# A change to a kernel

A Trainium2 kernel in Tile for eight cores. Each change is traced through the code before it is run; then its result is given, and at the end why.

## The inputs

From the reference program:

~~~python
kernel_name = 'mk_adaln_d1_jaxref_r8_1b26e7'
~~~

The reference program's inputs, by name, type and shape, before any split over the cores:

~~~text
L0_attn_x: bfloat16 [8, 1024, 128]
L0_attn_ln1_w: bfloat16 [6, 128]
L0_attn_ln1_b: bfloat16 [6, 128]
L0_attn_wq: bfloat16 [6, 128, 128]
L0_attn_wk: bfloat16 [6, 128, 128]
L0_attn_wv: bfloat16 [6, 128, 128]
L0_attn_wo: bfloat16 [6, 128, 128]
L0_attn_bo: bfloat16 [6, 128]
L0_attn_ln2_w: bfloat16 [6, 128]
L0_attn_ln2_b: bfloat16 [6, 128]
L0_attn_w1: bfloat16 [6, 128, 512]
L0_attn_w2: bfloat16 [6, 512, 128]
L0_ffn_w_gate: bfloat16 [352, 128]
L0_ffn_w_up: bfloat16 [352, 128]
L0_ffn_w_down: bfloat16 [128, 352]
L0_c: bfloat16 [8, 128]
L0_wmod: bfloat16 [128, 768]
~~~

## The kernel

This version passes the check below.

~~~python
from types import SimpleNamespace
import numpy as np
from concourse import mybir
F32 = mybir.dt.float32
F16 = mybir.dt.float16
BF16 = mybir.dt.bfloat16
I32 = mybir.dt.int32
F32R = mybir.dt.float32r
I16 = mybir.dt.int16
AF = mybir.ActivationFunctionType
OP = mybir.AluOpType
AX = mybir.AxisListType
ALL = ("core_a", "core_b", "hbm")
DEPTH = 6
LN_EPS = 1e-5
CHUNKS = ((0, 2), (2, 2), (4, 2), (6, 2))
STAGGER = 4000
X0_V = (0,)
NORM_V = (1, 4)
GLU_V = ()
WARM = 12
HX_G = (0, 1, 4)
GX_G = (1, 3, 4)
GM_G = (1, 4)
NB_G = (0, 1)
LIMIT = 66.0
def input_shard_spec():
    return {"L0_attn_x": (ALL, None, None), "L0_c": (ALL, None)}
def _consts():
    ident = np.eye(128, dtype=np.float32)
    mask = np.kron(np.eye(8, dtype=np.float32), np.ones((16, 16), np.float32))
    c32 = np.concatenate([ident, mask], axis=1)
    cen = ident - np.float32(1.0 / 128.0)
    c16 = np.concatenate([ident, cen], axis=1).astype(np.float16)
    return c32, c16
def kernel(tc, ins, outs):
    nc = tc.nc
    V, S, G, T = nc.vector, nc.scalar, nc.gpsimd, nc.tensor
    ET = mybir.EngineType
    out = outs[0]
    x_in, c_in = ins["L0_attn_x"], ins["L0_c"]
    c32_np, c16_np = _consts()
    c32_d = nc.inline_tensor(c32_np, name="c32")
    c16_d = nc.inline_tensor(c16_np, name="c16")
    with (
        tc.sbuf_pool(name="const", bufs=1) as cp,
        tc.sbuf_pool(name="work", bufs=2) as wp,
        tc.sbuf_pool(name="wq", bufs=1) as wp1,
        tc.sbuf_pool(name="small", bufs=4) as sp,
        tc.psum_pool(name="res", bufs=1) as rp,
        tc.psum_pool(name="tp", bufs=2) as tpp,
        tc.psum_pool(name="gp", bufs=1) as gpp,
        tc.psum_pool(name="mm", bufs=3) as mp,
    ):
        def mm(out_, lhsT, rhs, start=True, stop=True):
            T.matmul(out_, lhsT, rhs, start=start, stop=stop, skip_group_check=True)
        c32 = cp.tile([128, 256], F32, name="c32s")
        c16 = cp.tile([128, 256], F16, name="c16s")
        x0 = cp.tile([128, 8, 128], BF16, name="x0")
        rows = cp.tile([30, 128], BF16, name="rows")
        wqkv = cp.tile([128, DEPTH, 3, 128], BF16, name="wqkv")
        wo_b = cp.tile([128, DEPTH, 128], BF16, name="wo_b")
        w1 = cp.tile([128, DEPTH, 512], BF16, name="w1")
        w2 = cp.tile([128, DEPTH, 4, 128], BF16, name="w2")
        wmod = cp.tile([128, 768], BF16, name="wmod")
        wf_b = cp.tile([128, 1120], BF16, name="wf_b")
        xv = x_in[0].rearrange("(p j) d -> p j d", p=128)
        crow = cp.tile([1, 128], BF16, name="crow")
        def lw(n, l0, l1):
            return ins["L0_attn_" + n][l0:l1].rearrange("l p d -> p l d")
        S.dma_start(out=crow[:], in_=c_in[:, :])
        S.dma_start(out=wmod[:, 0:256], in_=ins["L0_wmod"][:, 0:256])
        S.preload_act_table_set("natural_log_exp_and_others")
        S.dma_start(out=c16[:], in_=c16_d[:, :])
        S.dma_start(out=wmod[:, 256:768], in_=ins["L0_wmod"][:, 256:768])
        for i, n in enumerate(("ln1_w", "ln1_b", "ln2_w", "ln2_b", "bo")):
            G.dma_start(out=rows[6 * i:6 * i + 6, :], in_=ins["L0_attn_" + n][:, :])
        nc.sync.dma_start(out=x0[:, 0:4], in_=xv[:, 0:4])
        nc.sync.dma_start(out=x0[:, 4:8], in_=xv[:, 4:8])
        nc.sync.dma_start(out=c32[:], in_=c32_d[:, :])
        for i, n in ((1, "wk"), (0, "wq"), (2, "wv")):
            nc.sync.dma_start(out=wqkv[:, :, i], in_=lw(n, 0, 6))
        for l0, l1 in ((0, 1), (1, 6)):
            nc.sync.dma_start(out=w1[:, l0:l1], in_=lw("w1", l0, l1))
            nc.sync.dma_start(out=w2[:, l0:l1], in_=ins["L0_attn_w2"][l0:l1].rearrange("l (c p) d -> p l c d", p=128))
            if l0 == 0:
                nc.sync.dma_start(out=wo_b[:], in_=lw("wo", 0, 6))
        for i, n in enumerate(("w_gate", "w_up")):
            w = ins["L0_ffn_" + n]
            G.memset(wf_b[96:128, 384 * i + 256:384 * i + 384], 0.0)
            nc.sync.dma_start(out=wf_b[:, 384 * i:384 * i + 256].rearrange("p (c d) -> p c d", c=2),
                              in_=w[0:256, :].rearrange("(c p) d -> p c d", p=128))
            nc.sync.dma_start(out=wf_b[0:96, 384 * i + 256:384 * i + 384], in_=w[256:352, :])
        nc.sync.dma_start(out=wf_b[:, 768:1120], in_=ins["L0_ffn_w_down"][:, :])
        id32, mask = c32[:, 0:128], c32[:, 128:256]
        id16, cen = c16[:, 0:128], c16[:, 128:256]
        eps = cp.tile([128, 1], F32, name="eps")
        V.memset(eps[:], LN_EPS)
        ones_r = cp.tile([128, 128], F32, name="ones_r")
        V.memset(ones_r[:], 1.0)
        ones_b = cp.tile([128, 1], BF16, name="ones_b")
        V.memset(ones_b[:], 1.0)
        onesb2 = cp.tile([128, 128], BF16, name="onesb2")
        V.memset(onesb2[:], 1.0)
        rows16 = cp.tile([30, 128], F32, name="rows16")
        vec = cp.tile([128, 31], F32, name="vec")
        vecb = cp.tile([128, 31], BF16, name="vecb")
        idb = cp.tile([128, 128], BF16, name="idb")
        mask_r = cp.tile([128, 128], F32R, name="mask_r")
        cen_r = cp.tile([128, 128], F32R, name="cen_r")
        wo = cp.tile([128, DEPTH, 128], F32R, name="wo")
        w99 = cp.tile([128, DEPTH], F32, name="w99")
        bias = cp.tile([128, DEPTH, 6], F32, name="bias")
        wqk = cp.tile([128, DEPTH, 2, 128], F16, name="wqk")
        wv = cp.tile([128, DEPTH, 128], F32R, name="wv")
        w1f = cp.tile([128, DEPTH, 512], F16, name="w1f")
        w12 = cp.tile([128, DEPTH, 128], F16, name="w12")
        cc = cp.tile([128, DEPTH, 128], F32, name="cc")
        fb = cp.tile([128, DEPTH, 128], BF16, name="fb")
        def prep(l):
            t = {}
            def pool_a():
                t["sa"] = wp.tile([128, 384], F32R, name="sa")
                G.tensor_scalar(t["sa"][:], wqkv[:, l].rearrange("p a b -> p (a b)"), vec[:, 1 + l:2 + l], 1.0, OP.mult, OP.mult)
                t["bob"] = wp.tile([128, 128], BF16, name="bob")
                G.tensor_copy(t["bob"][:], vecb[:, 25 + l:26 + l].to_broadcast([128, 128]))
            def pool_b():
                t["s1"] = wp.tile([128, 512], F16, name="s1")
                G.tensor_scalar(t["s1"][:], w1[:, l], w99[:, l:l + 1], 1.0, OP.mult, OP.mult)
            def qkv_mm():
                t["pa"] = ps = mp.tile([128, 512], F32, tag="mm", name="pa")
                mm(ps[:, 0:384], cen_r[:], t["sa"][:])
                mm(ps[:, 384:385], wqkv[:, l, 0], vecb[:, 7 + l:8 + l])
                mm(ps[:, 385:386], wqkv[:, l, 2], vecb[:, 7 + l:8 + l])
                for c in range(4):
                    mm(ps[:, 386 + c:387 + c], w1[:, l, 128 * c:128 * c + 128], vecb[:, 19 + l:20 + l])
            def qk_ev():
                S.copy(wqk[:, l].rearrange("p a b -> p (a b)"), t["pa"][:, 0:256])
            def v_ev():
                ps = t["pa"]
                S.copy(bias[:, l], ps[:, 384:390])
                S.copy(wv[:, l], ps[:, 256:384])
                G.tensor_scalar(bias[:, l, 2:6], bias[:, l, 2:6], 0.99, 1.0, OP.mult, OP.mult)
                t["bv"] = wp.tile([128, 128], F32R, name="bv")
                G.tensor_copy(t["bv"][:], bias[:, l, 1:2].to_broadcast([128, 128]))
                t["cb"] = wp.tile([128, 4, 128], F16, name="cb")
                G.tensor_copy(t["cb"][:], bias[:, l, 2:6].unsqueeze(2).to_broadcast([128, 4, 128]))
            def w1_mm():
                t["pb"] = mp.tile([128, 512], F32, tag="mm", name="pb")
                mm(t["pb"][:], cen, t["s1"][:])
            def w1_ev():
                S.copy(w1f[:, l], t["pb"][:])
            def w1t_mm():
                t["pc"] = mp.tile([128, 1024], F16, tag="mm", name="pc")
                for c in range(4):
                    T.transpose(t["pc"][:, 128 * c:128 * c + 128], w1f[:, l, 128 * c:128 * c + 128], id16)
            def w1t_ev():
                t["w1T"] = wp.tile([128, 512], F16, name="w1T")
                S.copy(t["w1T"][:], t["pc"][:, 0:512])
            def w2_mm():
                t["pd"] = ps = gpp.tile([128, 512], F32, tag="g", name="pd")
                for c in range(4):
                    mm(ps[:, 0:128], t["w1T"][:, 128 * c:128 * c + 128], w2[:, l, c], c == 0, c == 3)
                for c in range(4):
                    mm(ps[:, 128:256], t["cb"][:, c], w2[:, l, c], c == 0, c == 3)
                mm(ps[:, 256:384], t["bv"][:], wo[:, l], True, False)
                mm(ps[:, 256:384], t["bob"][:], idb[:], False, True)
            def cc_ev():
                V.tensor_scalar(cc[:, l], t["pd"][:, 256:384], 0.125, None, OP.mult)
            def w12_ev():
                V.tensor_scalar(w12[:, l], t["pd"][:, 0:128], 0.01 / 0.99, None, OP.mult)
            def fb_ev():
                V.tensor_scalar(fb[:, l], t["pd"][:, 128:256], 0.01 / 0.99 / 128, None, OP.mult)
            def everything():
                for f in (pool_a, pool_b, qkv_mm, qk_ev, v_ev, w1_mm, w1_ev, w1t_mm, w1t_ev, w2_mm, cc_ev, w12_ev, fb_ev):
                    f()
            return SimpleNamespace(**{k: v for k, v in locals().items() if callable(v)})
        def moments(src, n):
            st = sp.tile([128, n, 6], F32, name="st")
            mv = sp.tile([128, n, 2], F32, name="mv")
            for j in range(n):
                V.bn_stats(st[:, j], src(j))
            for j in range(n):
                V.bn_aggr(mv[:, j], st[:, j])
            return mv
        def stats(src, n):
            mv = moments(src, n)
            return mv, rstd(mv, n)
        def rstd(mv, n):
            lnv = sp.tile([128, n], F32, name="lnv")
            S.activation(lnv[:], mv[:, :, 1], AF.Ln, bias=eps[:, 0:1])
            r = sp.tile([128, n], F32, name="r")
            S.activation(r[:], lnv[:], AF.Exp, scale=-0.5)
            return r
        def norm_act(dst, src, mv, r, n):
            nmr = sp.tile([128, n], F32, name="nmr")
            V.scalar_tensor_tensor(nmr[:], mv[:, :, 0], -1.0, r[:], OP.mult, OP.mult)
            for j in range(n):
                S.activation(dst(j), src(j), AF.Identity, bias=nmr[:, j:j + 1], scale=r[:, j:j + 1])
        res = [rp.tile([128, 4, 128], F32, name=f"res{h}") for h in range(2)]
        mod = cp.tile([128, 6, 128], F32, name="mod")
        sgb = cp.tile([128, 128], F16, name="sgb")
        hx = cp.tile([128, 8, 128], F32, name="hx")
        mv0, r0 = {}, {}
        def x0_stats(h):
            mv0[h] = moments(lambda j: x0[:, 4 * h + j], 4)
        def modulation():
            cps = mp.tile([128, 512], F32, tag="mm", name="cps")
            mm(cps[:, 0:1], crow[:], ones_b[0:1, :])
            V.tensor_copy(vec[:, 0:1], cps[:, 0:1])
            sg = cp.tile([128, 3], F32, name="sg")
            S.activation(sg[:, 0:1], vec[:, 0:1], AF.Exp, scale=-1.0)
            S.activation(sg[:, 1:2], sg[:, 0:1], AF.Ln, bias=1.0)
            S.activation(sg[:, 2:3], sg[:, 1:2], AF.Exp, scale=-1.0)
            return sg
        def modulation2(sg):
            V.tensor_scalar(sgb[:], ones_r[:], sg[:, 2:3], vec[:, 0:1], OP.mult, OP.mult)
            mps = mp.tile([128, 512], F32, tag="mm", name="mps")
            mm(mps[:, 0:128], sgb[:], wmod[:, 128:256])
            V.tensor_scalar(mod[:, 1], mps[:, 0:128], 1.0, None, OP.add)
            seed_sa()
        def seed_sa():
            for h in range(2):
                mm(res[h][:], sgb[:], wmod[:, 0:128].unsqueeze(1).to_broadcast([128, 4, 128]), True, True)
        def h_a(h):
            norm_act(lambda j: hx[:, 4 * h + j], lambda j: x0[:, 4 * h + j], mv0[h], r0[h], 4)
        def h_b(h):
            hb = hx[:, 4 * h:4 * h + 4]
            V.tensor_tensor(hb, hb, mod[:, 1].unsqueeze(1).to_broadcast([128, 4, 128]), OP.mult)
            V.tensor_tensor(res[h][:], res[h][:], hb, OP.add)
        def vectors():
            V.tensor_copy(rows16[:], rows[:])
            vps = gpp.tile([128, 512], F32, tag="g", name="vps")
            T.transpose(vps[:, 0:30], rows16[:], id32[0:30, 0:30])
            V.tensor_copy(vec[:, 1:31], vps[:, 0:30])
            V.tensor_copy(vecb[:, 1:31], vec[:, 1:31])
        def pool_consts():
            G.tensor_copy(cen_r[:], cen)
            G.tensor_copy(mask_r[:], mask)
            G.tensor_copy(idb[:], id16)
            G.tensor_scalar(w99[:], vec[:, 13:19], 0.99, 1.0, OP.mult, OP.mult)
        preps = [prep(l) for l in range(DEPTH)]
        class LN:
            def __init__(self, nm):
                self.nm = nm
                self.y = [wp.tile([128, 4, 128], F16, name=f"y{nm}{h}") for h in range(2)]
                self.yT = [wp.tile([128, 4, 128], F16, name=f"yT{nm}{h}") for h in range(2)]
                self.r, self.tp, self.mv = {}, {}, {}
            def src(self, p):
                return res[p // 2][:, 2 * (p % 2):2 * (p % 2) + 2]
            def st(self, p, rs=True):
                self.mv[p] = moments(lambda j: self.src(p)[:, j], 2)
                if rs:
                    self.rs(p)
            def rs(self, p):
                self.r[p] = rstd(self.mv[p], 2)
            def tt(self, p):
                y = self.y[p // 2][:, 2 * (p % 2):2 * (p % 2) + 2]
                V.tensor_tensor(y, self.src(p), self.r[p][:].unsqueeze(2).to_broadcast([128, 2, 128]), OP.mult)
                tp = tpp.tile([128, 2, 128], F16, tag="tp", name="tp" + self.nm)
                for j in range(2):
                    T.transpose(tp[:, j], y[:, j], id16)
                self.tp[p] = tp
            def ev(self, p, act):
                (S.copy if act else V.tensor_copy)(self.yT[p // 2][:, 2 * (p % 2):2 * (p % 2) + 2], self.tp[p][:])
        def warm(n):
            t = mp.tile([128, 512], F32, tag="mm", name="warm")
            for _ in range(n):
                mm(t[:], id16, w1f[:, 0])
        def attn(l, N, fill):
            ek = [wp.tile([128, 4, 128], BF16, name=f"ek{h}") for h in range(2)]
            qp, eq, sps, lns, lne, qs = {}, {}, {}, {}, {}, {}
            def k_mm(h):
                kp = mp.tile([128, 4, 128], F32, tag="mm", name="kp")
                for j in range(4):
                    mm(kp[:, j], N.yT[h][:, j], wqk[:, l, 1])
                S.activation(ek[h][:], kp[:], AF.Exp)
            def q_mm(h):
                qp[h] = mp.tile([128, 4, 128], F32, tag="mm", name="qps")
                mm(qp[h][:], wqk[:, l, 0], N.yT[h][:])
            def q_exp(h):
                eq[h] = wp.tile([128, 4, 128], F32R, name="eq")
                S.activation(eq[h][:], qp[h][:], AF.Exp, bias=bias[:, l, 0:1])
            def q_sum(h):
                sps[h] = tpp.tile([128, 512], F32, tag="tp", name="sps")
                mm(sps[h][:], mask_r[:], eq[h][:])
            def q_inv(h):
                lns[h] = wp.tile([128, 512], F32, name="lns")
                S.activation(lns[h][:], sps[h][:], AF.Ln)
                lne[h] = wp.tile([128, 4, 128], F32, name="lne")
                S.activation(lne[h][:].rearrange("p a b -> p (a b)"), lns[h][:], AF.Exp, scale=-1.0)
            def q_fin(h):
                qs[h] = wp.tile([128, 4, 128], F16, name="qs")
                V.tensor_tensor(qs[h][:], eq[h][:], lne[h][:], OP.mult)
            gt = None
            def alloc_g():
                nonlocal gt
                gt = gpp.tile([128, 512], F32, tag="g", name="gt")
            def g_mm(h):
                for j in range(4):
                    mm(gt[:, 0:128], N.y[h][:, j], ek[h][:, j], h + j == 0, h + j == 4)
                for j in range(4):
                    mm(gt[:, 128:129], ek[h][:, j], ones_b[:], False, h + j == 4)
            k_mm(0)
            q_mm(0)
            q_exp(0)
            fill("e0")
            N.ev(2, False)
            fill("e1")
            N.ev(3, False)
            fill("e2")
            k_mm(1)
            fill("k")
            q_mm(1)
            q_exp(1)
            q_sum(0)
            q_inv(0)
            alloc_g()
            g_mm(0)
            g_mm(1)
            warm(1)
            gts = wp.tile([128, 128], F32R, name="gts")
            V.tensor_copy(gts[:], gt[:, 0:128])
            rs = sp.tile([128, 1], F32, name="rsk")
            V.reciprocal(rs[:], gt[:, 128:129])
            q_sum(1)
            q_inv(1)
            mm(gt[:, 256:384], wv[:, l], gts[:])
            warm(1)
            cxs = wp.tile([128, 128], F32R, name="cxs")
            V.tensor_tensor(cxs[:], gt[:, 256:384], mask, OP.mult)
            mm(gt[:, 384:512], cxs[:], wo[:, l])
            fill("g0")
            q_fin(0)
            M = wp.tile([128, 128], F16, name="M")
            V.scalar_tensor_tensor(M[:], gt[:, 384:512], rs[:, 0:1], cc[:, l], OP.mult, OP.add)
            fill("g1")
            q_fin(1)
            for h in range(2):
                for j in range(4):
                    mm(res[h][:, j], qs[h][:, j], M[:], False, True)
            fill("g")
        def ffn(l, fill, last):
            L = LN("f")
            hp, hd = {}, {}
            def h_mm(h, c):
                hp[h, c] = gpp.tile([128, 512], F32, tag="g", name="hpg") if c == 3 else mp.tile([128, 512], F32, tag="mm", name="hp")
                mm(hp[h, c][:], w1f[:, l, 128 * c:128 * c + 128], L.yT[h][:])
            def relu(h, c, act):
                hd[h, c] = wp.tile([128, 512], F16, name="hd", bufs=4)
                b = bias[:, l, 2 + c:3 + c]
                if act:
                    S.activation(hd[h, c][:], hp[h, c][:], AF.Relu, bias=b)
                else:
                    V.tensor_scalar(hd[h, c][:], hp[h, c][:], b, 0.0, OP.add, OP.max)
            def o_mm(h, c):
                for j in range(4):
                    mm(res[h][:, j], hd[h, c][:, 128 * j:128 * j + 128], w2[:, l, c], False, True)
            def const_mm(h):
                mm(res[h][:], onesb2[:], fb[:, l].unsqueeze(1).to_broadcast([128, 4, 128]), False, True)
            def lin_mm(h):
                for j in range(4):
                    mm(res[h][:, j], L.yT[h][:, j], w12[:, l], False, True)
            L.st(0)
            L.st(1)
            L.st(2)
            warm(6)
            L.tt(0)
            L.tt(1)
            const_mm(0)
            L.ev(0, True)
            L.ev(1, True)
            L.tt(2)
            L.st(3)
            h_mm(0, 0)
            relu(0, 0, True)
            fill("p0")
            h_mm(0, 1)
            L.ev(2, False)
            L.tt(3)
            h_mm(0, 2)
            relu(0, 1, False)
            relu(0, 2, True)
            L.ev(3, False)
            lin_mm(0)
            h_mm(0, 3)
            o_mm(0, 0)
            relu(0, 3, False)
            fill("mid")
            o_mm(0, 1)
            const_mm(1)
            h_mm(1, 0)
            relu(1, 0, True)
            o_mm(0, 2)
            h_mm(1, 1)
            relu(1, 1, False)
            h_mm(1, 2)
            relu(1, 2, True)
            o_mm(0, 3)
            lin_mm(1)
            N = None if last else LN("a")
            h_mm(1, 3)
            relu(1, 3, True)
            if not last:
                N.st(0)
            o_mm(1, 0)
            if not last:
                N.st(1)
            o_mm(1, 1)
            o_mm(1, 2)
            o_mm(1, 3)
            if not last:
                fill("w")
                N.st(2)
                N.st(3)
                fill("w2")
                warm(3)
                N.tt(0)
                N.tt(1)
                N.ev(0, True)
                N.ev(1, True)
                N.tt(2)
                N.tt(3)
            return N
        sq = wp1.tile([128, DEPTH, 2, 128], BF16, name="sq")
        bound = cp.tile([128, 3 * DEPTH + 1], F32, name="bound")
        flag = cp.tile([1, 1], I32, name="flag")
        def bound_sq():
            G.tensor_tensor(sq[:], wqk[:], wqk[:], OP.mult)
        def bound_mm():
            bp = mp.tile([128, 512], F32, tag="mm", name="bp")
            for l in range(DEPTH):
                for i in range(2):
                    mm(bp[:, 2 * l + i:2 * l + i + 1], sq[:, l, i], ones_b[:])
            S.activation(bound[:, 0:12], bp[:, 0:12], AF.Ln, scale=128.0)
            S.activation(bound[:, 0:12], bound[:, 0:12], AF.Exp, scale=0.5)
            S.activation(bound[:, 12:18], bias[:, :, 0], AF.Abs)
            bq = bound[:, 0:12].rearrange("p (l i) -> p l i", i=2)[:, :, 0]
            G.tensor_tensor(bq, bq, bound[:, 12:18], OP.add)
        def bound_max():
            V.tensor_reduce(bound[:, 18:19], bound[:, 0:12], AX.X, OP.max)
            bt = mp.tile([128, 512], F32, tag="mm", name="bt")
            T.transpose(bt[0:1, 0:128], bound[:, 18:19], id32)
            V.tensor_reduce(bound[0:1, 12:13], bt[0:1, 0:128], AX.X, OP.max)
            V.tensor_scalar(flag[:], bound[0:1, 12:13], LIMIT, None, OP.is_lt)
        def true_max_layers():
            seed_sa()
            for h in range(2):
                V.tensor_tensor(res[h][:], res[h][:], hx[:, 4 * h:4 * h + 4], OP.add)
            for l in range(DEPTH):
                true_max_attn(l)
                ffn(l, lambda point: None, True)
        def true_max_attn(l):
            N = LN("a")
            for p in range(4):
                N.st(p)
                N.tt(p)
                N.ev(p, True)
            ek = [wp.tile([128, 4, 128], BF16, name=f"ek{h}") for h in range(2)]
            km = sp.tile([128, 4], F32, name="km")
            kT = []
            for h in range(2):
                kT.append(mp.tile([128, 512], F32, tag="mm", name="kT"))
                mm(kT[h][:], wqk[:, l, 1], N.yT[h][:])
                V.tensor_reduce(km[:, h:h + 1], kT[h][:], AX.X, OP.max)
            V.tensor_tensor(km[:, 2:3], km[:, 0:1], km[:, 1:2], OP.max)
            V.tensor_scalar(km[:, 3:4], km[:, 2:3], -1.0, None, OP.mult)
            for h in range(2):
                eT = wp.tile([128, 4, 128], BF16, tag="yTf0", name="eT")
                S.activation(eT[:].rearrange("p a b -> p (a b)"), kT[h][:], AF.Exp, bias=km[:, 3:4])
                tp = tpp.tile([128, 4, 128], BF16, tag="tp", name="tpk")
                for j in range(4):
                    T.transpose(tp[:, j], eT[:, j], idb[:])
                V.tensor_copy(ek[h][:], tp[:])
            gt = gpp.tile([128, 512], F32, tag="g", name="gt")
            for h in range(2):
                for j in range(4):
                    mm(gt[:, 0:128], N.y[h][:, j], ek[h][:, j], h + j == 0, h + j == 4)
                for j in range(4):
                    mm(gt[:, 128:129], ek[h][:, j], ones_b[:], False, h + j == 4)
            gts = wp.tile([128, 128], F32R, name="gts")
            V.tensor_copy(gts[:], gt[:, 0:128])
            rs = sp.tile([128, 1], F32, name="rsk")
            V.reciprocal(rs[:], gt[:, 128:129])
            mm(gt[:, 256:384], wv[:, l], gts[:])
            cxs = wp.tile([128, 128], F32R, name="cxs")
            V.tensor_tensor(cxs[:], gt[:, 256:384], mask, OP.mult)
            mm(gt[:, 384:512], cxs[:], wo[:, l])
            M = wp.tile([128, 128], F16, name="M")
            V.scalar_tensor_tensor(M[:], gt[:, 384:512], rs[:, 0:1], cc[:, l], OP.mult, OP.add)
            bd = wp.tile([128, 128], F32, tag="bv", name="bd")
            V.tensor_scalar(bd[:], id32, bias[:, l, 0:1], None, OP.mult)
            for h in range(2):
                qt = mp.tile([128, 4, 128], F32, tag="mm", name="qt")
                for j in range(4):
                    mm(qt[:, j], N.yT[h][:, j], wqk[:, l, 0], True, False)
                    mm(qt[:, j], ones_r[:], bd[:], False, True)
                qm = wp.tile([128, 32], F32, name="qm")
                e = wp.tile([128, 32, 16], F32, tag="lns", name="qe")
                qv = qt[:].rearrange("p a (b k) -> p (a b) k", k=16)
                V.tensor_reduce(qm[:], qv, AX.X, OP.max)
                V.tensor_tensor(e[:], qv, qm[:].unsqueeze(2).to_broadcast([128, 32, 16]), OP.subtract)
                S.activation(e[:], e[:], AF.Exp)
                V.tensor_reduce(qm[:], e[:], AX.X, OP.add)
                V.reciprocal(qm[:], qm[:])
                qn = wp.tile([128, 4, 128], F16, tag="qs", name="qn")
                V.tensor_tensor(qn[:].rearrange("p a (b k) -> p (a b) k", k=16), e[:],
                                qm[:].unsqueeze(2).to_broadcast([128, 32, 16]), OP.mult)
                tp = tpp.tile([128, 4, 128], F16, tag="tp", name="tpq")
                for j in range(4):
                    T.transpose(tp[:, j], qn[:, j], id16)
                qs = wp.tile([128, 4, 128], F16, name="qs")
                V.tensor_copy(qs[:], tp[:])
                for j in range(4):
                    mm(res[h][:, j], qs[:, j], M[:], False, True)
        def quant(dst, src, nb, bview, am_view, pool, nm, xe, re, dts):
            dt, sdt = dts
            bufs = 1 if nm[-1].isdigit() else 2
            it, em, cm = (I32, 0x7F800000, 1.5 * 2 ** 22) if dt is F32 else (I16, 0x7C00, 768.0)
            am = wp.tile([128, nb], F32, name="am" + nm, bufs=bufs)
            V.tensor_reduce(am[:], am_view, AX.X, OP.max, apply_absolute_value=True)
            yield
            rs = wp.tile([128, nb], F32, name="rs" + nm, bufs=bufs)
            rn = wp.tile([128, nb], F32, name="rn" + nm, bufs=bufs)
            V.tensor_scalar(rs[:], am[:], (1.0 + 2.0 ** -21) / 6.0, 1e-12, OP.mult, OP.max)
            yield
            V.reciprocal(rn[:], rs[:])
            yield
            sc = wp.tile([128, nb], sdt, name="sc" + nm, bufs=bufs)
            V.tensor_scalar(sc[:], am[:], 1.0 / 6.0, 1e-12, OP.mult, OP.max)
            yield
            xn = pool.tile([128, nb * 16], dt, name="xn" + nm, bufs=1)
            ct = pool.tile([128, nb * 16], dt, name="ct" + nm, bufs=1)
            xe[0].tensor_tensor(bview(xn, False), src, bview(rn, True), OP.mult)
            yield
            V.tensor_scalar(ct[:].bitcast(it), xn[:].bitcast(it), em, None, OP.bitwise_and)
            yield
            V.tensor_scalar(ct[:], ct[:], 1.0, cm, OP.max, OP.mult)
            yield
            re.tensor_tensor(xn[:], xn[:], ct[:], OP.add)
            yield
            re.tensor_tensor(xn[:], xn[:], ct[:], OP.subtract)
            yield
            xe[1].tensor_tensor(dst, bview(xn, False), bview(sc, True), OP.mult)
            yield
        wguT = cp.tile([128, 2, 352], F16, name="wguT")
        wdT = cp.tile([128, 3, 128], F16, name="wdT")
        wq16 = cp.tile([128, 6, 128], F16, name="wq16")
        wd16 = cp.tile([128, 352], F16, name="wd16")
        def kb(a):
            return lambda t, b: (t[:].rearrange("p (a b) -> p a b", a=a).unsqueeze(2).to_broadcast([128, a, 16, t.shape[1] // a])
                                 if b else t[:].rearrange("p (a k b) -> p a k b", a=a, k=16))
        def quant_gu(i):
            src = wf_b[:, 384 * i:384 * i + 384]
            return quant(wq16[:, 3 * i:3 * i + 3].rearrange("p a (k b) -> p a k b", k=16),
                  src.rearrange("p (a b k) -> p a k b", a=3, k=16), 24, kb(3),
                  src.rearrange("p (b k) -> p b k", k=16), wp1, "w", (G, G), G, (F32, F32))
        def quant_d():
            src = wf_b[:, 768:1120]
            return quant(wd16[:].rearrange("p (a k b) -> p a k b", a=1, k=16), src.rearrange("p (a b k) -> p a k b", a=1, k=16),
                  22, kb(1), src.rearrange("p (b k) -> p b k", k=16), wp1, "d", (G, G), G, (F32, F32))
        def quant_T():
            for i in range(2):
                tp = mp.tile([128, 1024], F16, tag="mm", name="tpw")
                for c in range(3):
                    n = 128 if c < 2 else 96
                    T.transpose(tp[:, 128 * c:128 * c + n], wq16[0:n, 3 * i + c, :], id16[0:n, 0:n])
                V.tensor_copy(wguT[:, i].rearrange("p (k b) -> p b k", k=16), tp[:, 0:352].rearrange("p (b k) -> p b k", k=16))
            tp = mp.tile([128, 1024], F16, tag="mm", name="tpw")
            for c in range(3):
                n = 128 if c < 2 else 96
                T.transpose(tp[0:n, 128 * c:128 * c + 128], wd16[:, 128 * c:128 * c + n], id16)
            V.tensor_tensor(wdT[:, 0:2], tp[:, 0:256].rearrange("p (a b) -> p a b", a=2), bc2(gates[:, 1]), OP.mult)
            V.tensor_tensor(wdT[0:96, 2, :], tp[0:96, 256:384], gates[0:96, 1], OP.mult)
        def mod_row(i):
            mps_ = tpp.tile([128, 512], F32, tag="tp", name="mps2")
            mm(mps_[:, 0:128], sgb[:], wmod[:, 128 * i:128 * i + 128])
            V.tensor_scalar(mod[:, i], mps_[:, 0:128], 1.0 if i == 4 else 0.0, None, OP.add)
        def gate(k, i):
            sgn = wp.tile([128, 128], F32, name="sgn")
            mag = wp.tile([128, 128], F32, name="mag")
            V.tensor_scalar(sgn[:], mod[:, i], 0.0, 2.0, OP.is_ge, OP.mult)
            V.scalar_tensor_tensor(mag[:], mod[:, i], -1.0, mod[:, i], OP.mult, OP.max)
            V.tensor_scalar(mag[:], mag[:], 0.25, None, OP.max)
            V.scalar_tensor_tensor(gates[:, k], sgn[:], -1.0, mag[:], OP.add, OP.mult)
        gates = cp.tile([128, 2, 128], F32, name="gates")
        def take(g, n=None):
            def go():
                for _ in g if n is None else range(n):
                    if n is not None:
                        next(g)
            return go
        q0, q1, q2 = quant_gu(0), quant_gu(1), quant_d()
        def first_prep():
            preps[1].w1_mm()
            preps[1].w1_ev()
            preps[2].pool_b()
        extra = {(0, "mid"): [lambda: mod_row(2)], (1, "mid"): [lambda: mod_row(5)], (2, "mid"): [lambda: mod_row(3), lambda: gate(0, 2)],
                 (3, "mid"): [lambda: mod_row(4)], (4, "mid"): [lambda: gate(1, 5)], (0, "k"): [preps[0].w2_mm, preps[0].cc_ev, preps[0].w12_ev, preps[0].fb_ev, first_prep], (1, "k"): [take(q0, 5)], (2, "k"): [take(q0), take(q1, 5)],
                 (3, "k"): [take(q1), take(q2, 5)], (4, "k"): [take(q2)], (5, "k"): [quant_T], (5, "e0"): [bound_sq], (5, "mid"): [bound_mm]}
        def inter(*gens):
            gens = list(gens)
            while gens:
                for g in list(gens):
                    if next(g, g) is g:
                        gens.remove(g)
        chunks = CHUNKS
        nt = [n for _, n in chunks]
        outs_sb = [cp.tile([128, n, 128], BF16, name=f"outs_sb{q}") for q, n in enumerate(nt)]
        every = [cp.tile([128, 8, 256], BF16, name=f"every{i}") for i in range(4)]
        x1 = [cp.tile([128, n, 128], F32, name=f"x1_{q}") for q, n in enumerate(nt)]
        hh = [cp.tile([128, n, 128], F32, name=f"hh{q}") for q, n in enumerate(nt)]
        h2q = [cp.tile([128, n, 352], BF16, name=f"h2q{q}") for q, n in enumerate(nt)]
        def bc2(t, n=2):
            return t.unsqueeze(1).to_broadcast([128, n, 128])
        def tiles_view(n):
            return lambda t, b: (t[:].rearrange("p (a b) -> p a b", a=n).unsqueeze(2).to_broadcast([128, n, 16, t.shape[1] // n])
                                 if b else t[:].rearrange("p (a k b) -> p a k b", a=n, k=16))
        mvs, rds = {}, {}
        def x1_q(q):
            j, n = chunks[q]
            V.tensor_tensor(x1[q][:], res[j // 4][:, j % 4:j % 4 + n], bc2(gates[:, 0], n), OP.mult)
        def x0_q(q, eng):
            j, n = chunks[q]
            eng.tensor_tensor(x1[q][:], x1[q][:], x0[:, j:j + n], OP.add)
        def mom_q(q):
            mvs[q] = moments(lambda j: x1[q][:, j], nt[q])
        def final_steps(cx):
            steps = {}
            def v1(n):
                return 64 + 1.05 * n
            def v2(n):
                return 62 + 0.53 * n
            def v4(n):
                return 66 + 0.265 * n
            def act(n):
                return 51 + 0.833 * n
            def pool(n):
                return 40 + 2.4 * n
            def small(n):
                return [v2(n), 58 + 6.5 * n, v2(n)]
            def quarter(q):
                n = nt[q]
                tiles = range(n)
                w, wide = 128 * n, 352 * n
                def add(name, eng, ns, after, work, take=(), give=()):
                    steps[q, name] = (eng, ns, [n if isinstance(n, tuple) else (q, n) for n in after], work, take, give)
                def pick(on_pool):
                    return G if q in on_pool else V
                def chain(nm, el, nb, gen, after, x_pool, m_pool):
                    x, m = ("G", pool(el)) if x_pool else ("V", v1(el)), ("G", pool(el)) if m_pool else ("V", v2(el))
                    at = [("V", v1(el))] + [("V", t) for t in small(nb)] + [x, ("V", v4(el)), ("V", v4(el)), ("V", v2(el)), ("V", v2(el)), m]
                    for i, (eng, t) in enumerate(at):
                        add(f"{nm}{i}", eng, t, after, lambda: next(gen))
                        after = [f"{nm}{i}"]
                add("x1", "V", v1(w), [(-1, "late")] if chunks[q][0] > 3 else [], lambda: x1_q(q))
                if q in X0_V:
                    add("x0", "V", v1(w), ["x1"], lambda: x0_q(q, V))
                else:
                    add("x0", "G", pool(w), ["x1"], lambda: x0_q(q, G))
                add("mom", "V", 60 + 290 * n, ["x0"], lambda: mom_q(q))
                add("rstd", "A", 400, ["mom"], lambda: rstd_q(q))
                if q in NORM_V:
                    add("nv", "V", 60 + 560 * n, ["rstd"], lambda: norm_v(q))
                    hh_done = "nv"
                else:
                    add("nmr", "V", 71, ["rstd"], lambda: nmr_q(q))
                    add("na", "A", 390 * n, ["nmr", (len(nt) - 1, "rstd")], lambda: norm_a(q))
                    add("nb", *(("G", pool(w)) if q in NB_G else ("V", v1(w))), ["na"], lambda: pick(NB_G).tensor_tensor(hh[q][:], hh[q][:], bc2(mod[:, 4], n), OP.mult))
                    add("nc", "G", pool(w), ["nb"], lambda: G.tensor_tensor(hh[q][:], hh[q][:], bc2(mod[:, 3], n), OP.add))
                    hh_done = "nc"
                hq[q] = wp.tile([128, n, 128], F16, name=f"hq{q}", bufs=1)
                g = quant(hq[q][:].rearrange("p a (k b) -> p a k b", k=16), hh[q][:].rearrange("p a (b k) -> p a k b", k=16),
                          8 * n, tiles_view(n), hh[q][:].rearrange("p a (b k) -> p (a b) k", k=16), wp, f"h{q}", (pick(HX_G), V), V, (F16, F16))
                before = []
                chain("h", w, 8 * n, g, [hh_done], q in HX_G, False)
                add("hT", "P", 110 * n, ["h9"], lambda: h_T(q), ("tp",))
                add("hC", "A", act(w), ["hT"], lambda: h_C(q), (), ("tp",))
                for j in tiles:
                    before = []
                    add(f"ga{j}", "P", 300, ["hC"], lambda j=j: gate_mm(q, j), ("mm",))
                    add(f"si{j}", "A", 344, [f"ga{j}", (-1, "table")] + before, lambda j=j: silu(q, j), (), ("mm",))
                    add(f"up{j}", "P", 300, [f"ga{j}"], lambda j=j: up_mm(q, j), ("mm",))
                    if q in GLU_V:
                        add(f"mu{j}", "V", 435, [f"si{j}", f"up{j}"], lambda j=j: glu_v(q, j), (), ("mm",))
                        continue
                    add(f"us{j}", "A", 344, [f"up{j}"] + before, lambda j=j: up_copy(q, j), (), ("mm",))
                    add(f"mu{j}", "G", 883, [f"si{j}", f"us{j}"], lambda j=j: glu(q, j))
                before = []
                h2[q] = wp.tile([128, n, 352], F32, name=f"h2{q}", bufs=1)
                g = quant(h2q[q][:].rearrange("p a (k b) -> p a k b", k=16), h2[q][:].rearrange("p a (k b) -> p a k b", k=16),
                          22 * n, tiles_view(n), h2[q][:].rearrange("p a (k b) -> p a b k", k=16), wp, f"g{q}", (pick(GX_G), pick(GM_G)), V, (F16, BF16))
                chain("g", wide, 22 * n, g, [f"mu{j}" for j in tiles], q in GX_G, q in GM_G)
                for c in range(3):
                    tag = "mm" if c == 1 else "tp"
                    add(f"dT{c}", "P", 110 * n, ["g9"], lambda c=c: down_T(q, c), (tag,))
                    if c == 1 and q == len(nt) - 1:
                        add(f"dC{c}", "V", v1(w) - 60, [f"dT{c}"], lambda c=c: down_C(q, c, V.tensor_copy), (), (tag,))
                    else:
                        add(f"dC{c}", "A", act(w), [f"dT{c}"], lambda c=c: down_C(q, c, S.copy), (), (tag,))
                add("dn", "P", 330 * n, ["dC0", "dC1", "dC2"], lambda: down_mm(q), ("mm",))
                add("out", "V", v1(w), ["dn"], lambda: out_q(q), (), ("mm",))
                add("cast", "D", 728 * n, ["out"], lambda: cast(q, cx))
                if chunks[q][0] + n in (2, 4, 6, 8):
                    add("store", "D", 1600, ["cast"] + ([(q - 1, "cast")] if n == 1 else []), lambda: store(chunks[q][0] // 2, cx))
            for q in range(len(nt)):
                quarter(q)
            bank = gpp.tile([128, 512], F32, tag="g", name="bank")
            for i in range(WARM):
                steps[9, f"w{i}"] = ("P", 250, [(9, f"w{i - 1}") if i else (len(nt) - 2, "g0")], lambda: mm(bank[:], id16, w1f[:, 0]), (), ())
            steps[-1, "late"] = ("L", 1200, [], lambda: None, (), ())
            steps[-1, "table"] = ("A", 1283, [(q, "rstd") for q in range(len(nt))], lambda: S.preload_act_table_set("silu_and_others"), (), ())
            return steps
        def emit(steps, depth):
            def lag(a, k):
                if k[1] in ("cast", "store"):
                    return 540 if k[1] == "cast" else 1350
                return 127 if steps[a][0] == steps[k][0] else 200
            rank = {}
            def way(k):
                if k not in rank:
                    eng, ns = steps[k][:2]
                    rank[k] = ns + max([way(n) + lag(k, n) for n in steps if k in steps[n][2]], default=0)
                return rank[k]
            free, end, held, holds = {}, {}, {p: [] for p in depth}, {}
            left = {k: way(k) + STAGGER * (3 - (k[0] if k[1] not in ("x1", "x0", "mom", "rstd", "late", "table") else -1)) for k in steps}
            while left:
                ready = {}
                for k in left:
                    eng, ns, after, work, take, give = steps[k]
                    if any(a not in end for a in after):
                        continue
                    t = max([free.get(eng, 0)] + [end[a] + lag(a, k) for a in after])
                    for p in take:
                        if len(held[p]) >= depth[p]:
                            given = held[p][-depth[p]][0]
                            t = max(t, given + 200)
                    if t < 1e9:
                        ready[k] = t
                first = min(ready, key=lambda k: ready[k])
                near = [k for k in ready if steps[k][0] == steps[first][0] and ready[k] <= ready[first] + 100]
                k = max(near, key=lambda k: left[k])
                eng, ns, after, work, take, give = steps[k]
                work()
                del left[k]
                free[eng] = end[k] = ready[k] + ns
                for p in take:
                    holds[k] = [1e9]
                    held[p].append(holds[k])
                if give:
                    holds[next(a for a in reversed(after) if a in holds)][0] = end[k]
            return max(end.values())
        hq, h2 = {}, {}
        hqT, pst, sl, us, h2T = {}, {}, {}, {}, {}
        def rstd_q(q):
            rds[q] = rstd(mvs[q], nt[q])
        def norm_v(q):
            for j in range(nt[q]):
                V.scalar_tensor_tensor(hh[q][:, j], x1[q][:, j], mvs[q][:, j, 0:1], mod[:, 4], OP.subtract, OP.mult)
            for j in range(nt[q]):
                V.scalar_tensor_tensor(hh[q][:, j], hh[q][:, j], rds[q][:, j:j + 1], mod[:, 3], OP.mult, OP.add)
        nmr = {}
        def nmr_q(q):
            nmr[q] = sp.tile([128, nt[q]], F32, name="nmr")
            V.scalar_tensor_tensor(nmr[q][:], mvs[q][:, :, 0], -1.0, rds[q][:], OP.mult, OP.mult)
        def norm_a(q):
            for j in range(nt[q]):
                S.activation(hh[q][:, j], x1[q][:, j], AF.Identity, bias=nmr[q][:, j:j + 1], scale=rds[q][:, j:j + 1])
        def h_T(q):
            pst[q] = tpp.tile([128, 1024], F16, tag="tp", name="tph")
            for j in range(nt[q]):
                T.transpose(pst[q][:, 128 * j:128 * j + 128], hq[q][:, j], id16)
        def h_C(q):
            hqT[q] = wp.tile([128, 128 * nt[q]], F16, name="hqT")
            S.copy(hqT[q][:], pst[q][:, 0:128 * nt[q]])
        def gate_mm(q, j):
            pst[q, j] = mp.tile([128, 512], F32, tag="mm", name="gp")
            mm(pst[q, j][:, 0:352], hqT[q][:, 128 * j:128 * j + 128], wguT[:, 0])
        def silu(q, j):
            sl[j] = wp.tile([128, 352], F32, name="sl", bufs=4)
            S.activation(sl[j][:], pst[q, j][:, 0:352], AF.Silu)
            sl[q, j] = sl[j]
        def up_mm(q, j):
            pst[q, j, 1] = mp.tile([128, 512], F32, tag="mm", name="up")
            mm(pst[q, j, 1][:, 0:352], hqT[q][:, 128 * j:128 * j + 128], wguT[:, 1])
        def up_copy(q, j):
            us[q, j] = wp.tile([128, 352], F32, name="us", bufs=4)
            S.copy(us[q, j][:], pst[q, j, 1][:, 0:352])
        def glu_v(q, j):
            V.tensor_tensor(h2[q][:, j], sl[q, j][:], pst[q, j, 1][:, 0:352], OP.mult)
        def glu(q, j):
            G.tensor_tensor(h2[q][:, j], sl[q, j][:], us[q, j][:], OP.mult)
        def down_T(q, c):
            if q not in h2T:
                h2T[q] = wp.tile([128, 3, 128 * nt[q]], BF16, name="h2T")
            n = 128 if c < 2 else 96
            pool, tag = (mp, "mm") if c == 1 else (tpp, "tp")
            pst[q, c, 2] = tp = pool.tile([128, 1024], BF16, tag=tag, name="tpg")
            for j in range(nt[q]):
                T.transpose(tp[0:n, 128 * j:128 * j + 128], h2q[q][:, j, 128 * c:128 * c + n], idb[:])
        def down_C(q, c, copy):
            n = 128 if c < 2 else 96
            copy(h2T[q][0:n, c], pst[q, c, 2][0:n, 0:128 * nt[q]])
        def down_mm(q):
            ops[q] = op = mp.tile([128, nt[q], 128], F32, tag="mm", name="op")
            for j in range(nt[q]):
                for c in range(3):
                    n = 128 if c < 2 else 96
                    mm(op[:, j], h2T[q][0:n, c, 128 * j:128 * j + 128], wdT[0:n, c], c == 0, c == 2)
        ops = {}
        def out_q(q):
            V.tensor_tensor(outs_sb[q][:], ops[q][:], x1[q][:], OP.add)
        def cast(q, cc_):
            j, n = chunks[q]
            cc_.remote_dma_broadcast_einops(every[j // 2][:, :, 128 * (j % 2):128 * (j % 2 + n)], outs_sb[q][:].rearrange("p a b -> p (a b)"),
                                            remote_sem=cc_.sems[q], repeat="R p f -> S p R f")
        def store(i, cc_):
            for q, (j, n) in enumerate(chunks):
                if j // 2 == i:
                    cc_.wait_inc(cc_.sems[q], 16, acquire=[every[i][:, :, 128 * (j % 2):128 * (j % 2 + n)]])
            nc.sync.dma_start(out=out[:, :, :].rearrange("r (p j) d -> p r j d", p=128)[:, :, 2 * i:2 * i + 2],
                              in_=every[i][:].rearrange("p r (j d) -> p r j d", j=2))
        def final():
            h2T.clear()
            with tc.collective(replica_groups=[list(range(8))], shared_outs=[e[:] for e in every], sems=len(chunks)) as cx:
                emit(final_steps(cx), {"tp": 2, "mm": 3})
        with tc.manual_schedule(engines={ET.PE, ET.Activation, ET.DVE, ET.Pool}):
            x0_stats(0)
            sg_ = modulation()
            r0[0] = rstd(mv0[0], 4)
            x0_stats(1)
            r0[1] = rstd(mv0[1], 4)
            h_a(0)
            h_a(1)
            modulation2(sg_)
            vectors()
            pool_consts()
            preps[0].pool_a()
            preps[0].pool_b()
            G.tensor_copy(wo[:], wo_b[:])
            preps[1].pool_a()
            preps[1].pool_b()
            N = LN("a")
            h_b(0)
            N.st(0)
            N.st(1)
            h_b(1)
            preps[0].qkv_mm()
            preps[0].qk_ev()
            preps[0].v_ev()
            N.tt(0)
            N.tt(1)
            N.st(2)
            N.st(3)
            N.ev(0, True)
            N.ev(1, True)
            preps[0].w1_mm()
            preps[0].w1_ev()
            N.tt(2)
            N.tt(3)
            preps[0].w1t_mm()
            preps[0].w1t_ev()
            for l in range(DEPTH):
                ready = preps[l]
                cur = preps[l + 1] if l + 1 < DEPTH else None
                far = preps[l + 2] if l + 2 < DEPTH else None
                def fill(point):
                    if cur:
                        if point == "g0":
                            cur.qkv_mm()
                        elif point == "g1":
                            cur.v_ev()
                            cur.qk_ev()
                        elif point == "g":
                            cur.w1t_mm()
                        elif point == "p0":
                            cur.w1t_ev()
                            if far:
                                far.pool_a()
                            if l + 3 < DEPTH:
                                preps[l + 3].pool_b()
                        elif point == "w2":
                            cur.w2_mm()
                    if far and point == "w":
                        far.w1_mm()
                        far.w1_ev()
                    if l:
                        if point == "e0":
                            ready.cc_ev()
                        elif point == "e1":
                            ready.w12_ev()
                        elif point == "e2":
                            ready.fb_ev()
                    for f in extra.get((l, point), ()):
                        f()
                attn(l, N, fill)
                N = ffn(l, fill, l + 1 == DEPTH)
            final()
            bound_max()
            es = [ET.PE, ET.Activation, ET.DVE, ET.Pool, ET.SP]
            safe = nc.values_load(flag[:], engines=es, min_val=0, max_val=1)
            with tc.If(safe == 0, preferred_fallthrough_block=False):
                S.preload_act_table_set("natural_log_exp_and_others")
                true_max_layers()
                final()
~~~

## The check

Each version is built for the chip and then run in the instruction-level simulator with its race detector on. The run must end, and the outputs must be finite and agree with the reference within bounds. A version can fail by a data race, a semaphore race, a deadlock, NaN or inf, wrong values, a read of memory that it has not written, or a refusal by the build. The simulator fills memory that was never written with NaN and refuses most reads of bytes that still belong to an earlier tile. Tile gives a tile its slot at its first write; tiles of one tag take their slots in the order in which the code first writes them, while other ready work may be reordered; a deadlock over slots is found when the kernel is built.

## Change 1, to the kernel above

~~~diff
--- before.py
+++ after.py
@@ -163,6 +163,11 @@
                     mm(ps[:, 0:128], t["w1T"][:, 128 * c:128 * c + 128], w2[:, l, c], c == 0, c == 3)
                 for c in range(4):
                     mm(ps[:, 128:256], t["cb"][:, c], w2[:, l, c], c == 0, c == 3)
+                if l:
+                    c_mm(ps)
+            def c_mm(ps=None):
+                if ps is None:
+                    t["pd"] = ps = gpp.tile([128, 512], F32, tag="g", name="pd")
                 mm(ps[:, 256:384], t["bv"][:], wo[:, l], True, False)
                 mm(ps[:, 256:384], t["bob"][:], idb[:], False, True)
             def cc_ev():
@@ -304,21 +309,32 @@
             k_mm(0)
             q_mm(0)
             q_exp(0)
-            fill("e0")
-            N.ev(2, False)
-            fill("e1")
-            N.ev(3, False)
-            fill("e2")
-            k_mm(1)
-            fill("k")
-            q_mm(1)
-            q_exp(1)
+            if l == 0:
+                N.tt(2)
+                N.tt(3)
+                N.ev(2, False)
+                N.ev(3, False)
+                k_mm(1)
+                q_mm(1)
+                q_exp(1)
+                fill("k")
+            else:
+                fill("e0")
+                N.ev(2, False)
+                fill("e1")
+                N.ev(3, False)
+                fill("e2")
+                k_mm(1)
+                fill("k")
+                q_mm(1)
+                q_exp(1)
             q_sum(0)
             q_inv(0)
             alloc_g()
             g_mm(0)
             g_mm(1)
-            warm(1)
+            if l:
+                warm(1)
             gts = wp.tile([128, 128], F32R, name="gts")
             V.tensor_copy(gts[:], gt[:, 0:128])
             rs = sp.tile([128, 1], F32, name="rsk")
@@ -326,7 +342,8 @@
             q_sum(1)
             q_inv(1)
             mm(gt[:, 256:384], wv[:, l], gts[:])
-            warm(1)
+            if l:
+                warm(1)
             cxs = wp.tile([128, 128], F32R, name="cxs")
             V.tensor_tensor(cxs[:], gt[:, 256:384], mask, OP.mult)
             mm(gt[:, 384:512], cxs[:], wo[:, l])
@@ -591,13 +608,16 @@
                         next(g)
             return go
         q0, q1, q2 = quant_gu(0), quant_gu(1), quant_d()
+        def late_prep():
+            for f in ("w1_mm", "w1_ev", "w1t_mm", "w1t_ev", "w2_mm", "w12_ev", "fb_ev"):
+                getattr(preps[0], f)()
         def first_prep():
-            preps[1].w1_mm()
-            preps[1].w1_ev()
+            for f in ("w1_mm", "w1_ev", "w1t_mm", "w1t_ev"):
+                getattr(preps[1], f)()
             preps[2].pool_b()
-        extra = {(0, "mid"): [lambda: mod_row(2)], (1, "mid"): [lambda: mod_row(5)], (2, "mid"): [lambda: mod_row(3), lambda: gate(0, 2)],
-                 (3, "mid"): [lambda: mod_row(4)], (4, "mid"): [lambda: gate(1, 5)], (0, "k"): [preps[0].w2_mm, preps[0].cc_ev, preps[0].w12_ev, preps[0].fb_ev, first_prep], (1, "k"): [take(q0, 5)], (2, "k"): [take(q0), take(q1, 5)],
-                 (3, "k"): [take(q1), take(q2, 5)], (4, "k"): [take(q2)], (5, "k"): [quant_T], (5, "e0"): [bound_sq], (5, "mid"): [bound_mm]}
+        extra = {(0, "mid"): [first_prep, lambda: mod_row(2)], (1, "mid"): [lambda: mod_row(5)], (2, "mid"): [lambda: mod_row(3), lambda: gate(0, 2)],
+                 (3, "mid"): [lambda: mod_row(4)], (4, "mid"): [lambda: gate(1, 5)], (0, "k"): [preps[0].c_mm, preps[0].cc_ev], (0, "g"): [late_prep], (1, "k"): [take(q0, 5)], (2, "k"): [take(q0), take(q1, 5)],
+                 (3, "k"): [take(q1), take(q2, 5)], (4, "k"): [take(q2)], (5, "k"): [quant_T], (5, "e0"): [bound_sq], (5, "g0"): [bound_mm], (5, "g"): [bound_max]}
         def inter(*gens):
             gens = list(gens)
             while gens:
@@ -854,12 +874,6 @@
             N.st(3)
             N.ev(0, True)
             N.ev(1, True)
-            preps[0].w1_mm()
-            preps[0].w1_ev()
-            N.tt(2)
-            N.tt(3)
-            preps[0].w1t_mm()
-            preps[0].w1t_ev()
             for l in range(DEPTH):
                 ready = preps[l]
                 cur = preps[l + 1] if l + 1 < DEPTH else None
@@ -871,10 +885,11 @@
                         elif point == "g1":
                             cur.v_ev()
                             cur.qk_ev()
-                        elif point == "g":
+                        elif point == "g" and l:
                             cur.w1t_mm()
                         elif point == "p0":
-                            cur.w1t_ev()
+                            if l:
+                                cur.w1t_ev()
                             if far:
                                 far.pool_a()
                             if l + 3 < DEPTH:
@@ -896,7 +911,6 @@
                 attn(l, N, fill)
                 N = ffn(l, fill, l + 1 == DEPTH)
             final()
-            bound_max()
             es = [ET.PE, ET.Activation, ET.DVE, ET.Pool, ET.SP]
             safe = nc.values_load(flag[:], engines=es, min_val=0, max_val=1)
             with tc.If(safe == 0, preferred_fallthrough_block=False):
~~~

### Trace

1. The hunks in order.
 - `w2_mm` ends with `if l: c_mm(ps)`. A new `c_mm(ps=None)` holds the two matmuls into columns 256:384 and allocates its own `pd` (pool `gp`, tag `g`, one slot) when called bare.
 - `attn`, l == 0: `N.tt(2)`, `N.tt(3)` come after `q_exp(0)`, and `fill("k")` comes after `q_exp(1)`. Fills e0 to e2 are dropped.
 - Both `warm(1)` calls become `if l`.
 - `late_prep` is new. `first_prep` gains `w1t_mm`, `w1t_ev` for layer 1.
 - `extra`: `first_prep` moves to (0,"mid"), `c_mm`/`cc_ev` go to (0,"k"), `late_prep` to (0,"g"), `bound_mm` to (5,"g0"), `bound_max` to (5,"g").
 - The prologue loses layer 0's w1 chain and `N.tt(2)`, `N.tt(3)`.
 - Fills "g" and "p0" skip `w1t_mm`/`w1t_ev` at l == 0.
 - The trailing `bound_max()` is removed.

2. Names. `w2_mm` calls `c_mm`, defined after it in `prep`; it is a closure cell filled before any call. `locals()` includes cells, so `preps[0].c_mm` exists. `bound_max`, `late_prep` and `first_prep` are all defined before `extra`. For l = 1..5, `t["pd"] = ps` is set before `c_mm(ps)`, so `cc_ev` reads the same tile as before.

3. Does layer 0's `cc` receive written bytes? (0,"k") runs `c_mm()`: a fresh `pd`, `mm(ps[:, 256:384], t["bv"][:], wo[:, l], True, False)`, then the `bob`/`idb` product with start False. `bv` comes from `preps[0].v_ev`, `bob` from `pool_a`, `wo` from the Pool copy and `idb` from `pool_consts`, all issued in the prologue. `cc_ev` reads exactly 256:384, and M of layer 0 reads `cc` later. The first matmul's start clears the bank's bits and the second adds, as the Trainium skill's PSUM page states for first_mm. Closed.

4. The second `pd` of layer 0. `late_prep` calls `w2_mm` with l = 0: columns 0:128 and 128:256 are written, and `c_mm` is skipped. `w12_ev` reads 0:128 and `fb_ev` reads 128:256. Nothing reads 256:384 of this tile, since `cc_ev` already ran. No unwritten read.

5. The single slot of tag `g`, in order for layer 0: `vps` (read by `vec` copy), `pd` (read by `cc_ev`), `gt` (last read by M's `scalar_tensor_tensor`), `pd` again (last read `fb_ev`), `hpg` for (0,3) (read by `relu(0,3)`), `hpg` for (1,3), then `preps[1]`'s `pd` at "w2". Each last reader is issued before the next first writer, and no reader sits on its queue behind something needing the next tile. VectorE order at "k" is ev(2), ev(3), `cc_ev`, ahead of the `gts` copy that needs `gt`. No cycle.

6. `w1f[:, 0]` is now written only at (0,"g"). Who reads it earlier? `warm` reads `w1f[:, 0]`. Both `warm(1)` calls in `attn` are guarded by `if l`. The next is `warm(6)` in `ffn(0)`, after `fill("g")`, hence after `w1_ev`. `h_mm`, `const_mm` (reads `fb[:, 0]`) and `lin_mm` (reads `w12[:, 0]`) also follow. Closed by the guards.

7. Tag `tp`, two slots. `N.tt(0)`, `N.tt(1)` fill both; ScalarE's `ev(0, True)`, `ev(1, True)` are issued before `attn`. `tt(2)`, `tt(3)` take them, VectorE evacuates by `ev(2)`, `ev(3)`, then `k_mm(1)` reads the complete `yT[1]`. `q_sum(0)` takes the next slot. `r[2]`, `r[3]` are among four `r` buffers, and no further `rstd` runs before `tt(3)`. Closed.

8. Tag `mm`, three slots, layer 0: pa, kp0, qps0, kp1, qps1, pa of layer 1, then pb and pc of layer 0. ScalarE's reads come in the same order as PE's writes: `qk_ev`, `v_ev`, the four exponentials, then layer 1's `v_ev`/`qk_ev` at g1, then `w1_ev`, `w1t_ev`. At "mid" the tiles hp(0,0..2) have relus already issued; `preps[1]`'s pb and pc follow, with `w1_ev` behind relu(0,2) on ScalarE. No wait points backward.

9. SBUF tiles with longer lives, two buffers each.
 - `cb`: layer 0's is read in `late_prep`; layer 1's from g1 has the other slot; layer 2's comes in layer 1.
 - `bv`: same pattern, with layer 0's read ending at "k".
 - `bob`: layer 2's `pool_a` at p0 needs layer 0's, whose last read was at (0,"k").
 - `w1T`: layer 0 at "g", layer 1 at "mid", layer 2 in layer 1's p0.

10. `s1` order changes, since (0,"p0") precedes (0,"mid"): writes go 0, 1, 3, 2, 4, 5. Does Pool block for ever? Number 3 waits for `preps[0].w1_mm`, issued at (0,"g"). Number 2 waits for `preps[1].w1_mm`, the first line of `first_prep`, before `preps[2].pool_b()`. PE's use of 2 is at (0,"w"), of 3 at (1,"w"). Number 4 at (1,"p0") finds number 2's slot released at (0,"w"). Even if it had to take number 3's slot, it would wait for (1,"w"), and no PE work before that needs Pool work queued behind it. Number 5 at (2,"p0") likewise. No cycle either way.

11. Layer 1's w1 chain: `w1T` is made at (0,"mid"), and "g"/"p0" skip it at l = 0. `preps[1].w2_mm` at (0,"w2") reads it afterwards. From l = 1 on, `w1t_mm` at "g" and `w1t_ev` at "p0" remain, with `w1_mm` one layer earlier at "w". Complete.

12. The bound. `bound_sq` at (5,"e0") on Pool reads `wqk`, whose layer 5 was written at (4,"g1"). `bound_mm` at (5,"g0") reads `sq`; `bias[:, :, 0]` is complete since (4,"g1"). Ln and Exp are in the loaded set, and Abs is among the filler functions the Trainium skill's activation page says appear in every set. `bound_max` at (5,"g") reads columns 0:12 after Pool's add, a dependency Tile tracks, then overwrites `bound[0:1, 12:13]` after that add has read it. PE's transpose waits VectorE, VectorE waits Pool, Pool waits ScalarE; none waits on later PE work. `flag` lies in the bufs=1 pool, nothing rewrites it during `final()`, and `values_load` follows.

13. Forecast. No step leaves an unwritten read, a reversed order or a closed wait cycle; the arithmetic is unchanged apart from where it is issued. The riskiest new access is the late write of `w1f[:, 0]` against `warm`, closed by `if l:` and by `fill("g")` standing before `ffn`. Next is the swapped `s1` order, closed by `w1_mm` leading `first_prep`. The version is expected to pass.

Verdict before the run: it passes the check (chance of passing: 90 in 100).

### Result

The version passed the check.

## Why change 1 passed

A near version read memory that it had not written, or went out of bounds:

~~~text
concourse.bass_interp.WorkerFailure: Worker process crashed during simulation: 1 (exit code 1), 2 (exit code 1), 3 (exit code 1), 4 (exit code 1), 5 (exit code 1), 6 (exit code 1), 7 (exit code 1), 8 (exit code 1)
Worker 1 raised RuntimeError: Attempt to read data for sbuf tensor w1f_176 (id: 32) accessed memory that's uninitialized
(The other workers' errors are in this exception's `raised`, and on stderr.)
~~~

From that version to this one:

~~~diff
--- before.py
+++ after.py
@@ -334,5 +334,6 @@
             g_mm(0)
             g_mm(1)
-            warm(1)
+            if l:
+                warm(1)
             gts = wp.tile([128, 128], F32R, name="gts")
             V.tensor_copy(gts[:], gt[:, 0:128])
@@ -342,5 +343,6 @@
             q_inv(1)
             mm(gt[:, 256:384], wv[:, l], gts[:])
-            warm(1)
+            if l:
+                warm(1)
             cxs = wp.tile([128, 128], F32R, name="cxs")
             V.tensor_tensor(cxs[:], gt[:, 256:384], mask, OP.mult)
@@ -616,5 +618,5 @@
         extra = {(0, "mid"): [first_prep, lambda: mod_row(2)], (1, "mid"): [lambda: mod_row(5)], (2, "mid"): [lambda: mod_row(3), lambda: gate(0, 2)],
                  (3, "mid"): [lambda: mod_row(4)], (4, "mid"): [lambda: gate(1, 5)], (0, "k"): [preps[0].c_mm, preps[0].cc_ev], (0, "g"): [late_prep], (1, "k"): [take(q0, 5)], (2, "k"): [take(q0), take(q1, 5)],
-                 (3, "k"): [take(q1), take(q2, 5)], (4, "k"): [take(q2)], (5, "k"): [quant_T], (5, "e0"): [bound_sq], (5, "mid"): [bound_mm]}
+                 (3, "k"): [take(q1), take(q2, 5)], (4, "k"): [take(q2)], (5, "k"): [quant_T], (5, "e0"): [bound_sq], (5, "g0"): [bound_mm], (5, "g"): [bound_max]}
         def inter(*gens):
             gens = list(gens)
@@ -910,5 +912,4 @@
                 N = ffn(l, fill, l + 1 == DEPTH)
             final()
-            bound_max()
             es = [ET.PE, ET.Activation, ET.DVE, ET.Pool, ET.SP]
             safe = nc.values_load(flag[:], engines=es, min_val=0, max_val=1)
~~~

The change moves the only write of layer 0's `w1f` from the prologue, where `preps[0].w1_ev()` stood before the layer loop, to `late_prep` at `(0, "g")`. That point is the last line of `attn(0, ...)`. `warm` runs `mm(t[:], id16, w1f[:, 0])`, a read of exactly that slice, and `attn` called it twice before `fill("g")`.

The rule comes from the check: a matmul's read of memory never written is refused. A read issued before its only write has no earlier write to depend on.

The line that keeps it right is `if l:` before both `warm(1)` calls. With it the first `warm` is `warm(6)` in `ffn(0)`, after `fill("g")` has issued `w1_ev`. In the starting kernel the prologue's `preps[0].w1_ev()` protected the same lines.

The near version lacked the two guards. Its message names tensor `w1f_176` as uninitialized. It does not name the reading instruction; the first unguarded `warm(1)`, after `g_mm(1)`, is the likely reader. The moves of `bound_mm` and `bound_max` do not touch `w1f`.

On a chip. No chip run of this version is shown, and a pass in the simulator leaves that open.

The trace in hindsight. Step 6 decided it: it asked who reads `w1f[:, 0]` before the late write, found `warm`, and closed it with the two guards and with `fill("g")` standing before `ffn`.



The pass settles step 10's doubt about the `s1` order 0, 1, 3, 2, 4, 5: the build found no slot deadlock. It also bears out steps 5 and 8 on tags `g` and `mm`.

To carry over. When a change moves the first write of a buffer later, look for every read of it issued before the new place, including filler work such as `warm` whose result nobody uses.
